# A change to a kernel

A Trainium2 kernel in raw Bass. Each change is traced through the code before it is run; then its result is given, and at the end why.

## The inputs

The reference program's inputs, by name, type and shape:

~~~text
x: float32 [4, 256, 128]
ctx_1024: float32 [4, 256, 128]
mask_Bx1xSxS2_fk1: float32 [4, 1, 256, 256]
mask_Bx1xSxS2_bf1: bool [4, 1, 256, 256]
L0_attn_w_q: float32 [128, 16, 64]
L0_attn_w_k: float32 [128, 16, 64]
L0_attn_w_v: float32 [128, 16, 64]
L0_attn_w_o: float32 [128, 16, 64]
L0_xattn_Wq: float32 [128, 128]
L0_xattn_Wk: float32 [128, 128]
L0_xattn_Wv: float32 [128, 128]
L0_ffn_rhs: float32 [128, 128]
L1_attn_in_proj_w: float32 [512, 128]
L1_attn_conv_w: float32 [256, 1, 4]
L1_attn_conv_b: float32 [256]
L1_attn_x_proj_w: float32 [40, 256]
L1_attn_dt_proj_w: float32 [256, 8]
L1_attn_dt_proj_b: float32 [256]
L1_attn_A_log: float32 [256, 16]
L1_attn_D: float32 [256]
L1_attn_out_proj_w: float32 [128, 256]
L1_attn_conv_b_w: float32 [256, 1, 4]
L1_attn_conv_b_b: float32 [256]
L1_attn_x_proj_b_w: float32 [40, 256]
L1_attn_dt_proj_b_w: float32 [256, 8]
L1_attn_dt_proj_b_b: float32 [256]
L1_attn_A_b_log: float32 [256, 16]
L1_attn_D_b: float32 [256]
L1_xattn_wq: float32 [128, 128]
L1_xattn_bq: float32 [128]
L1_xattn_wk: float32 [128, 128]
L1_xattn_bk: float32 [128]
L1_xattn_wv: float32 [128, 128]
L1_xattn_bv: float32 [128]
L1_xattn_wo: float32 [128, 128]
L1_xattn_bo: float32 [128]
L1_ffn_ln_gamma: float32 [128]
L1_ffn_ln_beta: float32 [128]
L1_ffn_fc1_q: int32 [128, 512]
L1_ffn_fc1_scales: float32 [1, 512]
L1_ffn_fc1_bias: float32 [512]
L1_ffn_fc2_q: int32 [512, 128]
L1_ffn_fc2_scales: float32 [4, 128]
L1_ffn_fc2_bias: float32 [128]
L2_attn_Wq: float32 [128, 128]
L2_attn_Wk: float32 [128, 128]
L2_attn_Wv: float32 [128, 128]
L2_attn_Wg: float32 [128, 128]
L2_attn_Wgk1: float32 [128, 16]
L2_attn_Wgk2: float32 [16, 128]
L2_attn_bgk2: float32 [128]
L2_attn_gamma: float32 [128]
L2_attn_beta: float32 [128]
L2_attn_Wout: float32 [128, 128]
L2_xattn_Wsym: float32 [1, 64]
L2_xattn_Wq: float32 [192, 128]
L2_xattn_bq: float32 [128]
L2_xattn_Wk: float32 [192, 128]
L2_xattn_bk: float32 [128]
L2_xattn_Wv: float32 [192, 128]
L2_xattn_bv: float32 [128]
L2_xattn_Wo: float32 [128, 128]
L2_xattn_bo: float32 [128]
L2_xattn_distance_scale: float32 [1]
L2_xattn_parity_strength: float32 [1]
L2_xattn_localization_length: float32 [1]
L2_ffn_router_w: float32 [8, 128]
L2_ffn_w_gate: float32 [8, 176, 128]
L2_ffn_w_up: float32 [8, 176, 128]
L2_ffn_w_down: float32 [8, 128, 176]
L3_attn_wq: float32 [128, 128]
L3_attn_bq: float32 [128]
L3_attn_wk: float32 [128, 128]
L3_attn_bk: float32 [128]
L3_attn_wv: float32 [128, 128]
L3_attn_bv: float32 [128]
L3_attn_wo: float32 [128, 128]
L3_attn_bo: float32 [128]
L3_attn_rot_cos: float32 [512, 4]
L3_attn_rot_sin: float32 [512, 4]
L3_xattn_Wq: float32 [128, 128]
L3_xattn_Wkv: float32 [16, 128]
L3_xattn_Wc: float32 [128, 128]
L3_ffn_wqkv: float32 [2, 128, 1536]
L3_ffn_q_scale: float32 [2, 64]
L3_ffn_k_scale: float32 [2, 64]
L3_ffn_wo: float32 [2, 512, 128]
L3_ffn_ln_g: float32 [2, 128]
L3_ffn_ln_b: float32 [2, 128]
L3_ffn_w1: float32 [2, 128, 682]
L3_ffn_b1: float32 [2, 682]
L3_ffn_w2: float32 [2, 341, 128]
L3_ffn_b2: float32 [2, 128]
~~~

## The kernel

This version passes the check below. Parts that the changes do not touch are left out, as marked.

~~~python
import math
from contextlib import ExitStack
import numpy as np
import concourse.bass as bass
from concourse import mybir
F32 = mybir.dt.float32
U32 = mybir.dt.uint32
U8 = mybir.dt.uint8
I32 = mybir.dt.int32
ACT = mybir.ActivationFunctionType
ALU = mybir.AluOpType
AX = mybir.AxisListType
P = 128
B = 4
S = 256
T = B * S
# ... lines 17 to 24 left out
        self.nc, self.stack, self.dram, self.fields = nc, stack, dram, fields
# ... lines 26 to 28 left out
        self.bank = [stack.enter_context(nc.psum_tensor(f"bank{i}", [P, HALF], F32)) for i in range(8)]
# ... lines 30 to 37 left out
        return sum(n for g, _, _, n in self.fields.values() if g == group)
    def w(self, name):
        group, at, rows, n = self.fields[name]
        if group == "const":
            return self.const[0:rows, at:at + n]
        assert group == self.group, (group, self.group)
        return self.arena[self.stages.index(group) % 2][0:rows, at:at + n]
# ... lines 45 to 65 left out
        self.eng, self.sem, self.n, self.reg, self.per = eng, sem, 0, None, 0
    def link(self, ins):
        ins.then_inc(self.sem, 1)
        self.n += 1
        if self.reg is None:
            self.eng.wait_ge(self.sem, self.n)
        else:
            self.eng.wait_ge(self.sem, self.reg * self.per + self.n)
# ... lines 74 to 79 left out
def stream(K, tag, jobs, banks=8, dve_first=None, act_last=None, on_pool=None):
# ... lines 81 to 87 left out
        sem = Sems(nc, stack, tag)
        product_done = sem("product_done")
        taken = {"act": sem("taken_by_act"), "dve": sem("taken_by_dve")}
        block = stack.enter_context(nc.Block())
# ... lines 92 to 103 left out
        def _(act):
            for j, (eng, _, _, evacuate) in enumerate(jobs):
                if eng == "act":
                    act.wait_ge(product_done, j + 1)
                    evacuate(K.bank[j % banks]).then_inc(taken["act"], 1)
            if act_last:
                act_last(act)
        if on_pool:
            @block.gpsimd
            def _(pool):
                on_pool(pool)
        @block.vector
        def _(dve):
            K.chain = Chain(dve, sem("dve_own"))
            if dve_first:
                dve_first(dve)
            for j, (eng, _, _, evacuate) in enumerate(jobs):
                if eng == "dve":
                    dve.wait_ge(product_done, j + 1)
                    evacuate(K.bank[j % banks]).then_inc(taken["dve"], 1)
def weights_wait(K, sp, tag):
    i = K.stages.index(tag)
    K.group = tag
# ... lines 127 to 135 left out
        def _(sp):
            weights_wait(K, sp, tag)
def add_and_norm(K, tag, products=None, bias=None, y=None, add=None):
    nc, x = K.nc, K.x
    with ExitStack() as stack:
        sem = Sems(nc, stack, tag)
# ... lines 142 to 145 left out
        rooted, logged, own = sem("rooted"), sem("logged"), sem("dve_own")
        average = K.w("average")
        xh = [x[:, h * HALF:(h + 1) * HALF] for h in range(2)]
        block = stack.enter_context(nc.Block())
# ... lines 150 to 191 left out
def attention(K, tag, H, DH, q, k, v, outT, mask, masked_from, batches=B):
# ... lines 193 to 197 left out
    ident = K.w("ident")
# ... lines 199 to 201 left out
    with ExitStack() as stack:
        sem = Sems(nc, stack, tag)
        def sb(name, shape, dt=F32):
            return stack.enter_context(nc.sbuf_tensor(f"{tag}_{name}", shape, dt))
# ... lines 206 to 211 left out
        recip_done, scaled, turned = sem("recip_done"), sem("scaled"), sem("turned")
        taken = [sem("taken_by_dve"), sem("taken_by_act")]
        pv_done, out_taken = sem("pv_done"), sem("out_taken")
        block = stack.enter_context(nc.Block())
# ... lines 216 to 271 left out
        def _(act):
            def exponentials(i, side):
                act.wait_ge(max_done, 2 * i + side + 1)
                if i >= NB:
                    act.wait_ge(turned, 2 * (i - NB) + 2)
# ... lines 277 to 282 left out
            def take(i):
                act.wait_ge(turned, 2 * i + 2)
                if i >= NT:
                    act.wait_ge(pv_done, i - NT + 1)
                nc.scalar.activation(probsT[:, i % NT, 1], turned_bank[1][:, 0:WIDTH], ACT.Copy).then_inc(taken[1], 1)
# ... lines 288 to 294 left out
        def _(dve):
            nc.vector.tensor_copy(mask_bf[:], mask).then_inc(mask_ready, 1)
# ... lines 297 to 309 left out
            def take(i):
                dve.wait_ge(turned, 2 * i + 1)
                if i >= NT:
                    dve.wait_ge(pv_done, i - NT + 1)
                nc.vector.tensor_copy(probsT[:, i % NT, 0], turned_bank[0][:, 0:WIDTH]).then_inc(taken[0], 1)
            def take_out(i):
                b, g = units[i]
                dve.wait_ge(pv_done, i + 1)
                nc.vector.tensor_copy(outT[:, g, b * S:(b + 1) * S], out_bank[i % 2][:, 0:S]).then_inc(out_taken, 1)
# ... lines 319 to 329 left out
        def _(pool):
            for i in range(NU):
                pool.wait_ge(recip_done, i + 1)
                for sc in range(2):
                    part = probs[:, i % NB, :, columns[sc]]
                    last = nc.gpsimd.tensor_tensor(part, part, rsum[:, i % NB, :, sc:sc + 1].to_broadcast(
                        [P, 2, keys[sc].stop]), ALU.mult)
                last.then_inc(scaled, 1)
BF16 = mybir.dt.bfloat16
H8, DH8, NG8 = 16, 8, 4
# ... lines 340 to 345 left out
    sb = lambda name, shape, dt=F32: K.stack.enter_context(nc.sbuf_tensor(name, shape, dt))
    K.ident_bf, K.minus_rows = sb("ident_bf", [P, P], BF16)[:], sb("minus_rows", [P, 2, P], BF16)
    with nc.Block() as block:
        @block.vector
        def _(dve):
            nc.vector.tensor_copy(K.ident_bf, K.w("ident"))
            nc.vector.tensor_copy(K.minus_rows[:].rearrange("p t c -> p (t c)"), K.w("minus_rows"))
def head_buffers(K):
    sb = lambda name, shape, dt=F32: K.stack.enter_context(K.nc.sbuf_tensor(name, shape, dt))
    K.v_heads = sb("v_heads", [P, 2 * B, NG8, 4, 32])
    K.shiftsT, K.nothing = sb("shiftsT", [P, 2, 2, 2, 64], BF16), sb("nothing", [P, 8])
def clear_head_buffers(K, pool, cleared):
    nc = K.nc
    nc.gpsimd.memset(K.nothing[:], 0.0)
    nc.gpsimd.memset(K.shiftsT[:], 0.0)
    nc.gpsimd.memset(K.v_heads[:], 0.0).then_inc(cleared, 1)
    pool.wait_ge(cleared, 1)
# ... lines 363 to 369 stand in the diff
    SPB = 2 * NG8
    GATHER_AT, SUMS_AT, WARM = SPB + 3, SPB + 5, 4
    with ExitStack() as stack:
        def sb(name, shape, dt=F32):
            return stack.enter_context(nc.sbuf_tensor(f"{tag}_{name}", shape, dt))
        slots = nc.dram_tensor(f"{tag}_slots", (6, DH8, H8, B, 2, S), BF16, kind="Internal").ap()
        parts = [sb("k_parts", [P, 3, T], BF16), sb("q_parts", [P, 3, T], BF16)]
        rest = sb("rest", [P, 2, T])
        rows = sb("rows", [P, 2 * NG8, B, 2, S], BF16)
# ... lines 379 to 388 left out
        sem = Sems(nc, stack, tag)
# ... lines 390 to 392 left out
        stored, rows_in = [sem(f"stored{b}") for b in range(B)], [sem(f"rows_in{b}") for b in range(B)]
# ... lines 394 to 400 left out
        block = stack.enter_context(nc.Block())
# ... lines 402 to 404 left out
        source = (k, q)
# ... lines 406 to 419 left out
        def _(sp):
            for b in range(B):
                if b >= 1:
                    sp.wait_ge(rows_in[b - 1], 16 * 2)
                count = 0
                for part, ready in ((0, rounded), (1, rounded2), (2, split)):
                    for n in (KEYS, QUERIES):
# ... lines 427 to 435 stand in the diff
                                 slots[:, :, 8 * side:8 * side + 8, b].rearrange("s d h n t -> (s d) h (n t)")
                                 ).then_inc(rows_in[b], 16)
        @block.tensor
        def _(pe):
            if masked:
                for at in (1, 3):
                    last = nc.tensor.matmul(shifted_bank[at][:], K.w("ident"), K.x[:, 0:HALF], start=True, stop=True)
# ... lines 443 to 445 left out
                nc.tensor.matmul(out_bank[:], K.w("ident"), K.x[:, 0:HALF], start=True, stop=True)
            def row(n, side, p, c=None):
# ... lines 448 to 543 left out
        def _(act):
# ... lines 545 to 583 left out
            def invert_sums(b):
# ... lines 585 to 589 left out
                nc.scalar.activation(inv[:], inv[:], ACT.Exp, scale=-1.0).then_inc(inverted, 1)
# ... lines 591 to 606 left out
        def _(pool):
# ... lines 608 to 620 left out
            own = 0
            for n in range(NQ):
# ... lines 623 to 631 left out
                pool.wait_ge(pool_own, own + 1)
                nc.gpsimd.tensor_tensor(rest8, peak, part[0], ALU.subtract).then_inc(pool_own, 1)
                pool.wait_ge(pool_own, own + 2)
                nc.gpsimd.tensor_tensor(part[1], rest8, zero, ALU.add).then_inc(pool_own, 1)
                pool.wait_ge(pool_own, own + 3)
# ... lines 637 to 639 left out
        def _(dve):
# ... lines 641 to 664 left out
                last.then_inc(max_done, 1)
            def normalise(b):
                first, last = gathered[:, 0:S], gathered[:, S:2 * S]
                dve.wait_ge(inverted, b + 1)
                nc.vector.scalar_tensor_tensor(out=first, in0=first, scalar=K.w("first_rows"), in1=inv[:],
                                               op0=ALU.mult, op1=ALU.mult)
                nc.vector.scalar_tensor_tensor(out=last, in0=last, scalar=K.w("last_rows"), in1=inv[:],
# ... lines 672 to 680 stand in the diff
                    for side in range(2):
                        maximum(2 * (p + LEAD) + side)
                if p > SUMS_AT and (p - 2 - SUMS_AT) % SPB == 0:
                    normalise((p - 2 - SUMS_AT) // SPB)
            normalise(B - 1)
def halves(ap):
    return [ap[:, h * HALF:(h + 1) * HALF] for h in range(2)]
def copy_job(K, eng, rows, n, pairs, dst):
    def evacuate(bank):
        src = bank[0:rows, 0:n]
# ... lines 691 to 697 left out
def L0_attn(K):
    nc, x = K.nc, K.x
    H, DH = 16, 64
    NG = H // 2
    weights_in(K, "L0_attn")
    with ExitStack() as stack:
        outT = stack.enter_context(nc.sbuf_tensor("L0_attn_outT", [P, NG, T], F32))
        with ExitStack() as inner:
            q, k = (inner.enter_context(nc.sbuf_tensor(f"L0_attn_{n}", [P, NG, T], F32)) for n in "qk")
            v = inner.enter_context(nc.sbuf_tensor("L0_attn_v", [P, 2 * B, H * DH], F32))
            jobs = []
# ... lines 709 to 719 left out
            attention(K, "L0_attn_core", H, DH, q, k, v, outT,
                      mask=K.w("L0_attn.causal").rearrange("p (c m) -> p c m", c=2), masked_from=(0, P))
        add_and_norm(K, "L0_attn_norm", lambda h: [(K.w("L0_attn.wo")[:, g * P:(g + 1) * P],
                                                    outT[:, g, h * HALF:(h + 1) * HALF]) for g in range(NG)])
def L0_xattn(K):
    nc, x, ctx = K.nc, K.x, K.ctx
    weights_in(K, "L0_xattn")
    W = lambda n: K.w("L0_xattn." + n)
    decay = W("decayT").rearrange("p (c s) -> p c s", c=2)
    with ExitStack() as stack:
        def sb(name, shape):
            return stack.enter_context(nc.sbuf_tensor(f"L0_xattn_{name}", shape, F32))
        q, k, v = sb("q", [P, T]), sb("k", [P, T]), sb("v", [P, 2 * B, P])
        turned = sb("turned", [P, 2, 2, HALF])
        kept = sb("kept", [P, B, 2, S])
        with ExitStack() as inner:
            sem = Sems(nc, inner, "L0_xattn_project")
            product_done, turned_done, v_taken = sem("product_done"), sem("turned_done"), sem("v_taken")
            own = sem("dve_own")
# ... lines 739 to 741 left out
            def _(pe):
                for i, (src, w, ws, _, _, _) in enumerate(sides):
                    for h in range(2):
# ... lines 745 to 747 left out
                        last.then_inc(product_done, 1)
                for c4 in range(2):
                    pe.wait_ge(own, 3 * (c4 + 1))
                    for c in range(4):
                        tok = (4 * c4 + c) * P
                        last = nc.tensor.matmul(K.bank[2 * c4][:, c * P:(c + 1) * P], ctx[:, tok:tok + P], W("wv"),
                                                start=True, stop=True)
                    last.then_inc(product_done, 1)
            @block.scalar
            def _(act):
                for c4 in range(2):
                    act.wait_ge(product_done, 4 + c4 + 1)
                    nc.scalar.activation(v[:, 4 * c4:4 * c4 + 4, :], K.bank[2 * c4][:].rearrange(
                        "p (c d) -> p c d", c=4), ACT.Copy).then_inc(v_taken, 1)
# ... lines 762 to 790 left out
def L0_ffn(K):
    nc, x = K.nc, K.x
    weights_in(K, "L0_ffn")
    ident = K.w("ident")
    with ExitStack() as stack:
        def sb(name, shape):
            return stack.enter_context(nc.sbuf_tensor(f"L0_ffn_{name}", shape, F32))
        rows = sb("rows", [P, 2 * B, P])
        ints = sb("ints", [P, 2 * B, P])
        scale = sb("scale", [P, 2 * B])
# ... lines 801 to 812 left out
            own = sem("dve_own")
# ... lines 814 to 846 left out
    ident = K.w("ident")
    W = lambda n: K.w("L1_attn." + n)
    batches = lambda ap: ap.rearrange("p (b s) -> p b s", b=B)
    with ExitStack() as stack:
        def sb(name, shape, scope=stack, dtype=F32):
            return scope.enter_context(nc.sbuf_tensor(f"L1_attn_{name}", shape, dtype))
# ... lines 853 to 857 left out
        rows = [sb(f"rows{d}", [P, T], dtype=BF16) for d in range(2)]
        mirrored = sb("mirrored", [P, T], dtype=BF16)
        select = sb("select", [P, 2 * D_STATE, P], dtype=BF16)
# ... lines 861 to 864 left out
            spare = sb("spare", [P, DC, T], prep)
# ... lines 866 to 884 left out
                    own, convolved = sem("dve_own"), sem("convolved")
# ... lines 886 to 913 left out
                        def _(pool):
                            chain = Chain(pool, sem("pool_own"))
                            chain.link(nc.gpsimd.memset(ones[:], 1.0))
                            for part in (rows[0], rows[1], mirrored):
                                chain.link(nc.gpsimd.memset(part[96:, :], 0.0))
# ... lines 919 to 930 left out
                own, act_own, soft_done, parted = sem("dve_own"), sem("act_own"), sem("soft_done"), sem("parted")
# ... lines 932 to 978 left out
                def _(pool):
                    part_rows(nc.gpsimd, Chain(pool, parted), 0)
                    pool.wait_ge(backward_parted, 1)
                    nc.gpsimd.tensor_copy(batches(mirrored[0:96, :]), batches(rows[1][0:96, :])[:, :, ::-1])
                @block.tensor
                def _(pe):
                    for c in range(DC):
                        pe.wait_ge(added, c + 1)
                        for h in range(2):
                            nc.tensor.matmul(K.bank[4 + 2 * c + h][:], ident, conv[:, c, h * HALF:(h + 1) * HALF],
                                             start=True, stop=False, skip_group_check=True)
# ... lines 990 to 998 left out
                def _(pe):
                    pe.wait_ge(cleared, 1)
                    for j in range(4):
                        last = nc.tensor.matmul(K.bank[4 + j][:], ident, z[:, 0, 0], start=False, stop=True,
                                                skip_group_check=True)
                    last.then_inc(closed, 1)
                @block.vector
                def _(dve):
                    nc.vector.memset(z[:, 0, 0], 0.0).then_inc(cleared, 1)
                    dve.wait_ge(closed, 1)
                    for c in range(DC):
                        for h in range(2):
                            g = gate[:, c, h * HALF:(h + 1) * HALF]
                            nc.vector.tensor_tensor(g, K.bank[4 + 2 * c + h][:], g, ALU.mult)
# ... lines 1013 to 1016 left out
    ident = K.w("ident")
# ... lines 1018 to 1024 left out
        sem = Sems(nc, stack, "L1_attn_scan")
# ... lines 1026 to 1029 left out
        block = stack.enter_context(nc.Block())
# ... lines 1031 to 1146 left out
def head_jobs(K, pairs, bias, dst, scale, eng="dve"):
    jobs = []
# ... lines 1149 to 1167 left out
    W = lambda n: K.w("L1_xattn." + n)
    head_buffers(K)
    with ExitStack() as stack:
        def sb(name, shape, dt=F32):
            return stack.enter_context(nc.sbuf_tensor(f"L1_xattn_{name}", shape, dt))
        q, k, v = sb("q", [P, 1, T]), sb("k", [P, 1, T]), sb("v", [P, 2 * B, P])
        mask, maskT = sb("mask", [P, 2 * B, S]), sb("maskT", [P, 2 * B, S])
        outT = sb("outT", [P, T])
        sem = Sems(nc, stack, "L1_xattn_mask")
# ... lines 1177 to 1179 left out
            def _(sp):
                sp.dma_start(mask[:], K.dram["mask_added"]).then_inc(mask_in, 16)
                sp.dma_start(maskT[:], K.dram["mask_addedT"]).then_inc(mask_in, 16)
                weights_wait(K, sp, "L1_xattn")
# ... lines 1184 to 1197 left out
def norm_core(K, tag, src, dst, scale=None, shift=None):
    nc = K.nc
    with ExitStack() as stack:
        sem = Sems(nc, stack, tag)
# ... lines 1202 to 1204 left out
        var_done, rooted, own, logged = sem("var_done"), sem("rooted"), sem("dve_own"), sem("logged")
        average = K.w("average")
        block = stack.enter_context(nc.Block())
        @block.tensor
        def _(pe):
            for h in range(2):
                nc.tensor.matmul(K.bank[2 + h][:], K.w("centre"), halves(src)[h], start=True, stop=True
                                 ).then_inc(centred, 1)
            for h in range(2):
                pe.wait_ge(squared, h + 1)
                nc.tensor.matmul(K.bank[4 + h][:], average, square[:, h], start=True, stop=True).then_inc(var_done, 1)
# ... lines 1216 to 1228 left out
        def _(dve):
            chain = Chain(dve, own)
            for h in range(2):
                d = halves(dst)[h]
                dve.wait_ge(rooted, h + 1)
                chain.link(nc.vector.tensor_tensor(d, K.bank[2 + h][:], inv_std[:, h], ALU.mult))
                if scale is not None:
                    nc.vector.tensor_scalar(d, d, scale, shift, ALU.mult, ALU.add)
# ... lines 1237 to 1241 left out
    W = lambda n: K.w("L1_ffn." + n)
    with ExitStack() as stack:
        def sb(name, shape, dt=F32):
            return stack.enter_context(nc.sbuf_tensor(f"L1_ffn_{name}", shape, dt))
# ... lines 1246 to 1253 left out
            def _(sp):
                sp.dma_start(w1q[:], K.dram["fc1_q"]).then_inc(in_, 16)
                sp.dma_start(w2q[:], K.dram["fc2_q"]).then_inc(in_, 16)
            @block.vector
            def _(dve):
                chain = Chain(dve, own)
                dve.wait_ge(in_, 32)
                nc.vector.tensor_scalar(w1[:], w1q[:], 128.0, None, ALU.subtract)
                nc.vector.scalar_tensor_tensor(out=w2[:], in0=w2q[:], scalar=128.0, in1=W("fc2_scales"),
                                               op0=ALU.subtract, op1=ALU.mult)
        norm_core(K, "L1_ffn_pre", x, n, W("ln_gamma"), W("ln_beta"))
        jobs = []
# ... lines 1266 to 1280 left out
    W = lambda n: K.w("L2_attn." + n)
    RANK = 16
    with ExitStack() as stack:
        def sb(name, shape):
            return stack.enter_context(nc.sbuf_tensor(f"L2_attn_{name}", shape, F32))
# ... lines 1286 to 1297 left out
            own, act_own, soft_done, logged, decayed = (sem(n) for n in ("dve_own", "act_own", "soft_done", "logged",
                                                                         "decayed"))
            block = inner.enter_context(nc.Block())
            @block.scalar
            def _(act):
                chain = Chain(act, act_own)
                chain.link(nc.scalar.activation(o[:], gate[:], ACT.Abs))
                chain.link(nc.scalar.activation(o[:], o[:], ACT.Exp, scale=-1.0))
                nc.scalar.activation(o[:], o[:], ACT.Ln, bias=1.0).then_inc(soft_done, 1)
                act.wait_ge(logged, 1)
                nc.scalar.activation(gate[:], gate[:], ACT.Exp, scale=1 / 16.0).then_inc(decayed, 1)
            @block.vector
            def _(dve):
                dve.wait_ge(soft_done, 1)
                nc.vector.scalar_tensor_tensor(out=gate[:], in0=gate[:], scalar=0.0, in1=o[:], op0=ALU.min,
                                               op1=ALU.subtract).then_inc(logged, 1)
                dve.wait_ge(decayed, 1)
                nc.vector.memset(gate[:].rearrange("p (b s) -> p b s", b=B)[:, :, 0:1], 0.0)
# ... lines 1316 to 1363 left out
            def _(dve):
                nc.vector.tensor_tensor(o[:], o[:], outgate[:], ALU.mult)
# ... lines 1366 to 1368 left out
    W = lambda n: K.w("L2_xattn." + n)
    with ExitStack() as stack:
        def sb(name, shape, dt=F32):
            return stack.enter_context(nc.sbuf_tensor(f"L2_xattn_{name}", shape, dt))
        q, k, v = sb("q", [P, 1, T]), sb("k", [P, 1, T]), sb("v", [P, 2 * B, P])
        outT = sb("outT", [P, T])
        mask, keep = sb("mask", [P, 2 * B, S]), sb("keep", [P, 2 * B, S], U8)
        maskT, keepT = sb("maskT", [P, 2 * B, S]), sb("keepT", [P, 2 * B, S], U8)
        bias, near = sb("bias", [P, 2, S]), sb("near", [P, 1])
        sym = sb("sym", [P, 2 * S])
        sem = Sems(nc, stack, "L2_xattn_mask")
        mask_in, near_done, own, sym_done = sem("mask_in"), sem("near_done"), sem("dve_own"), sem("sym_done")
        with nc.Block() as block:
            @block.sync
            def _(sp):
                sp.dma_start(keep[:], K.dram["mask_kept"]).then_inc(mask_in, 16)
                sp.dma_start(keepT[:], K.dram["mask_keptT"]).then_inc(mask_in, 16)
                weights_wait(K, sp, "L2_xattn")
        with nc.Block() as block:
            @block.scalar
            def _(act):
                nc.scalar.activation(near[:], W("localization_length"), ACT.Exp, scale=-1.0).then_inc(near_done, 1)
            @block.vector
            def _(dve):
                nc.vector.tensor_scalar(sym[:], W("odd"), W("wsym"), None, ALU.mult)
# ... lines 1394 to 1420 left out
def L2_ffn(K):
    nc, x = K.nc, K.x
    weights_in(K, "L2_ffn")
    W = lambda n: K.w("L2_ffn." + n)
    E, M = 8, 8 * 176 // P
    ident = K.w("ident")
    with ExitStack() as stack:
        def sb(name, shape, dt=F32):
            return stack.enter_context(nc.sbuf_tensor(f"L2_ffn_{name}", shape, dt))
        probs, top = sb("probs", [P, 2 * B, E]), sb("top", [P, 2 * B, E])
        place, placef = sb("place", [P, 2 * B, E], U32), sb("placef", [P, 2 * B, E])
# ... lines 1432 to 1441 left out
            own, shifted, exp_done, cleared = sem("dve_own"), sem("shifted"), sem("exp_done"), sem("cleared")
            block = inner.enter_context(nc.Block())
            @block.scalar
            def _(act):
                act.wait_ge(shifted, 1)
                nc.scalar.activation(probs[:], probs[:], ACT.Exp).then_inc(exp_done, 1)
# ... lines 1448 to 1482 left out
            def _(pool):
                nc.gpsimd.memset(parts[:], 0.0).then_inc(cleared, 1)
                nc.gpsimd.tensor_copy(spread[:], W("spread"))
        stream(K, "L2_ffn_turn", [
            ("dve", 96, [(c * P, P, [(parts[:, 4 * c4 + c].rearrange("p r e -> p (r e)"), K.ident_bf)])
                         for c in range(4)],
             lambda bank, c4=c4: nc.vector.tensor_copy(halves(partsT)[c4], bank[0:96, :])) for c4 in range(2)])
        with ExitStack() as inner:
            sem = Sems(nc, inner, "L2_ffn_experts")
            up_done, silu_done, own, hidden_done, down_done = (sem(n) for n in (
# ... lines 1493 to 1517 left out
            def _(act):
                for j in range(len(items)):
                    act.wait_ge(up_done, j + 1)
                    if j >= 2:
                        act.wait_ge(hidden_done, j - 1)
                    nc.scalar.activation(silu[:, j % 2], K.bank[3 * (j % 2)][:], ACT.Silu).then_inc(silu_done, 1)
            @block.vector
            def _(dve):
                chain = Chain(dve, own)
                for j in range(len(items)):
                    dve.wait_ge(silu_done, j + 1)
                    if j >= 2:
                        dve.wait_ge(down_done, j - 1)
                    hj = hidden[:, j % 2]
# ... lines 1532 to 1638 stand in the diff
    weights_in(K, "L3_xattn")
    W = lambda n: K.w("L3_xattn." + n)
    ident = K.w("ident")
    KV = P + DH8
    with ExitStack() as stack:
        def sb(name, shape, dt=F32):
            return stack.enter_context(nc.sbuf_tensor(f"L3_xattn_{name}", shape, dt))
        q, k, v = sb("q", [P, 1, T]), sb("k", [P, 1, T]), sb("v", [P, 2 * B, P])
        outT = sb("outT", [P, T])
        with ExitStack() as prep:
            def sbp(name, shape, dt=F32):
                return prep.enter_context(nc.sbuf_tensor(f"L3_xattn_{name}", shape, dt))
            probe, kv = sbp("probe", [P, T]), sbp("kv", [P, 2 * B, KV])
            top, place, placef = sbp("top", [P, 2 * B, 8]), sbp("place", [P, 2 * B, 8], U32), sbp("placef", [P, 2 * B])
            scores = sbp("scores", [P, 2 * B, S])
            pick, pickT = sbp("pick", [P, 2 * B, S]), sbp("pickT", [P, 2 * B, S])
            jobs = [copy_job(K, "act", P, HALF, [(W("wq"), halves(x)[h])], halves(probe)[h]) for h in range(2)]
# ... lines 1656 to 1665 left out
            with ExitStack() as inner:
                own = Sems(nc, inner, "L3_xattn_pick")("own")
# ... lines 1668 to 1704 left out
        def _(dve):
            nc.vector.tensor_copy(dst[0:hp], K.x[0:hp])
        @block.gpsimd
        def _(pool):
            nc.gpsimd.memset(db[hp:, :, 0:1], 0.0)
            nc.gpsimd.tensor_copy(db[hp:, :, 1:], xb[hp:, :, 0:S - 1])
def add_to_x(K, tag, products, bias=None):
# ... lines 1712 to 1717 left out
def L3_ffn(K, layer):
# ... lines 1719 to 1721 left out
    NG = H // 2
    HM = 3
    weights_in(K, tag)
    W = lambda n: K.w(f"{tag}.{n}")
    with ExitStack() as stack:
        def sb(name, shape, scope=stack):
            return scope.enter_context(nc.sbuf_tensor(f"{tag}_{name}", shape, F32))
# ... lines 1729 to 1732 left out
                def _(dve):
                    nc.vector.tensor_copy(K.x0[:], x[:])
        shifted = sb("shifted", [P, T])
        outT = sb("outT", [P, NG, T])
        shift_tokens(K, tag + "_shift", shifted)
        with ExitStack() as attn:
            q, k = sb("q", [P, NG, T], attn), sb("k", [P, NG, T], attn)
            v = sb("v", [P, 2 * B, H * DH], attn)
            with ExitStack() as inner:
                sem = Sems(nc, inner, tag + "_qk")
                product_done, squared, norm_done, rooted = (sem(n) for n in ("product_done", "squared", "norm_done",
                                                                             "rooted"))
                own, turned, summed, finished = sem("dve_own"), sem("turned"), sem("summed"), sem("finished")
                bounded, logged = sem("bounded"), sem("logged")
                v_done, v_taken = sem("v_done"), sem("v_taken")
# ... lines 1748 to 1768 left out
                        nc.tensor.matmul(K.bank[6 + p % 2][:], shifted[:, p * P:(p + 1) * P], W("wv"),
                                         start=True, stop=True).then_inc(v_done, 1)
# ... lines 1771 to 1834 left out
                def _(pool):
                    for j in range(len(items)):
                        pool.wait_ge(turned, j + 1)
                        nc.gpsimd.tensor_tensor(part[:, j % 4, 0], part[:, j % 4, 0], part[:, j % 4, 1], ALU.add
                                                ).then_inc(summed, 1)
# ... lines 1840 to 1845 left out
        with ExitStack() as ff:
# ... lines 1847 to 1849 left out
            stream(K, tag + "_gates", [
                ("act", P, [(0, HALF, [(w1(HM + m), halves(shifted)[h])])],
                 lambda bank, m=m, h=h: nc.scalar.activation(gelu[:, m, at(h)], bank[:], ACT.Gelu,
                                                             bias=W("b1")[:, HM + m:HM + m + 1]))
# ... lines 1854 to 1867 left out
def decoder(nc, dram, fields, stages):
    with ExitStack() as stack:
        K = Core(nc, stack, dram, fields, stages)
        io = stack.enter_context(nc.semaphore("io"))
        Sems.start(nc)
        with nc.Block() as block:
            @block.sync
            def _(sp):
                sp.dma_start(K.x[:], dram["x"]).then_inc(io, 16)
                K.prefetch(sp, 0)
                sp.dma_start(K.const[:], dram["pack_const"]).then_inc(io, 16)
                sp.wait_ge(io, 32)
# ... lines 1880 to 1882 left out
        with nc.Block() as block:
            @block.sync
            def _(sp):
                sp.dma_start(dram["out"], K.x[:]).then_inc(io, 16)
                sp.wait_ge(io, 48)
def constants():
    f = np.float32
    row, col = np.arange(P)[:, None], np.arange(S)[None, :]
# ... lines 1891 to 1901 left out
    half_idx = np.arange(0, 64, 2, dtype=f)
    inv_freq = f(1.0) / f(10000.0) ** (half_idx / f(64))
    t = np.arange(S, dtype=f)
    freqs = (t[:, None] * inv_freq[None, :]).astype(np.float64)
    base = (half_idx + f(0.4 * 64)) / f(1.4 * 64)
    scale = base[None, :] ** ((t - S // 2) / f(32.0))[:, None]
    sign = np.repeat(np.array([-1, 1], f), 32)
    for side, sc in (("q", scale), ("k", f(1.0) / scale)):
        for n, fn, sg in (("cos", np.cos, 1), ("sin", np.sin, sign)):
# ... lines 1911 to 1921 stand in the diff
    base = (np.arange(0, P, 2, dtype=f) + f(0.4 * P)) / f(1.4 * P)
    pos = np.arange(S, dtype=f)
    scale = base[None, :] ** (pos[:, None] / f(512.0))
    freqs = f(1.0) / f(10000.0) ** (np.arange(half, dtype=f) / f(half))
    angle = (pos[:, None] * freqs[None, :]).astype(np.float64)
    sign = np.tile(np.array([-1, 1], f), half)[:, None]
    c = {}
    for side, sc in (("q", scale), ("k", f(1.0) / scale)):
# ... lines 1930 to 1940 left out
def parameters(i):
# ... lines 1942 to 1944 left out
    row, col = np.arange(P)[:, None], np.arange(S)[None, :]
# ... lines 1946 to 1968 left out
    column = lambda a: a.reshape(-1, 1)
    rows = lambda a: np.broadcast_to(a.reshape(1, -1), (P, a.size))
# ... lines 1971 to 1992 left out
    for n in ("distance_scale", "parity_strength", "localization_length"):
        p["L2_xattn." + n] = rows(i["L2_xattn_" + n])
    for n in ("gate", "up"):
        p["L2_ffn.w_" + n] = i["L2_ffn_w_" + n].reshape(-1, P).T
    p["L2_ffn.w_down"] = chunks(i["L2_ffn_w_down"].transpose(0, 2, 1).reshape(-1, P))
    p["L2_ffn.router"] = i["L2_ffn_router_w"].T
    p["L2_ffn.expert"] = np.broadcast_to(np.arange(8, dtype=np.float32), (P, 8))
    p["L2_ffn.spread"] = np.repeat(np.tile(np.eye(32, 8, dtype=np.float32), (3, 1)), 176, 1)
    pair = np.arange(P) ^ 1
# ... lines 2002 to 2017 stand in the diff
    wkv = i["L3_xattn_Wkv"].T
    p["L3_xattn.wkv"] = np.concatenate([np.repeat(wkv[:, :DH8], H8, 1), wkv[:, DH8:]], 1)
    p["L3_xattn.wc"] = i["L3_xattn_Wc"].T
    p["L3_xattn.position"] = np.broadcast_to(np.arange(S, dtype=np.float32), (P, S))
    for l in range(2):
        g, wqkv = f"L3_ffn{l}.", i["L3_ffn_wqkv"][l]
        other = np.arange(1024) ^ 32
        p[g + "wqk"], p[g + "wqk_swapped"], p[g + "wv"] = wqkv[:, :1024], wqkv[:, other], wqkv[:, 1024:]
# ... lines 2026 to 2032 left out
        wide = lambda a: np.concatenate([a, np.zeros((a.shape[0], 3 * P - hid), a.dtype)], 1)
# ... lines 2034 to 2054 left out
        at = sum(b.shape[1] for b in packs[group])
# ... lines 2056 to 2079 left out
~~~

## The check

Each version is built for the chip and then run in the instruction-level simulator with its race detector on. The run must end, and the outputs must be finite and agree with the reference within bounds. A version can fail by a data race, a semaphore race, a deadlock, NaN or inf, wrong values, a read of memory that it has not written, or a refusal by the build. The simulator fills memory that was never written with NaN and refuses most reads of bytes that still belong to an earlier tile.

## Change 1, to the kernel above

~~~diff
--- before.py
+++ after.py
@@ -363,7 +363,7 @@
     for j in range(NG8):
         at = DH8 * ((j + 2) % NG8)
         nc.gpsimd.memset(K.v_heads[:, :, j, :, at:at + DH8], 1.0)
-def attention8(K, tag, q, k, v, out, mask=None, maskT=None, by_feature=False):
+def attention8(K, tag, q, k, v, out, mask=None, maskT=None, regrouped=False):
     nc = K.nc
     masked = mask is not None
     NP, NQ, LEAD = 2 * NG8 * B, NG8 * B, 6
@@ -427,9 +427,16 @@
                         sp.wait_ge(ready, 2 * b + n + 1)
                         src = parts[n][:, part, tokens(b)]
                         for at in (SLOTS_K, SLOTS_Q)[n][part]:
-                            dst = slots[at, :, :, b, n].rearrange("s d h t -> (d h) s t")
-                            sp.dma_start(dst, src.unsqueeze(1).to_broadcast([P, dst.shape[1], S])).then_inc(stored[b], 16)
-                            count += 1
+                            if regrouped:
+                                for slot in range(6)[at]:
+                                    sp.dma_start(slots[slot, :, :, b, n].rearrange("d h t -> h d t"), src
+                                                 ).then_inc(stored[b], 16)
+                                    count += 1
+                            else:
+                                dst = slots[at, :, :, b, n].rearrange("s d h t -> (d h) s t")
+                                sp.dma_start(dst, src.unsqueeze(1).to_broadcast([P, dst.shape[1], S])
+                                             ).then_inc(stored[b], 16)
+                                count += 1
                 sp.wait_ge(stored[b], 16 * count)
                 for side in range(2):
                     sp.dma_start(rows[side_rows(side), :, b].rearrange("p h n t -> p h (n t)"),
@@ -672,9 +679,9 @@
                                                op0=ALU.mult, op1=ALU.mult).then_inc(scaled, 1)
                 dve.wait_ge(scaled, b + 1)
                 dst = out[:, tokens(b)]
-                if by_feature:
-                    dst = dst.rearrange("p (r f) -> p f r", f=16)
-                    first, last = (ap.rearrange("p (f r) -> p f r", f=16) for ap in (first, last))
+                if regrouped:
+                    dst = dst.rearrange("p (r fq f4) -> p f4 fq r", fq=4, f4=4)
+                    first, last = (ap.rearrange("p (f4 fq r) -> p f4 fq r", fq=4, f4=4) for ap in (first, last))
                 nc.vector.tensor_tensor(dst, first, last, ALU.add).then_inc(out_done, 1)
             for p in range(-LEAD, NP):
                 if p + LEAD < NP:
@@ -1532,107 +1539,128 @@
                     chain.link(nc.vector.tensor_tensor(hj, silu[:, j % 2], K.bank[3 * (j % 2) + 1][:], ALU.mult))
                     nc.vector.tensor_tensor(hj, hj, K.bank[3 * (j % 2) + 2][:], ALU.mult).then_inc(hidden_done, 1)
         add_and_norm(K, "L2_ffn_norm", y=[K.bank[6 + h][:] for h in range(2)])
-def regroup(K, tag, sources, wide, compact, slots):
+def regroup(K, q, k, v):
     nc = K.nc
-    xj = K.x[:].rearrange("p (bg j r) -> p j bg r", j=4, r=16)
-    jobs = [(n, f) for n in "qkv" for f in range(16)]
+    W = lambda n: K.w("L3_attn." + n)
+    order = "vkq"
+    x_of = K.x[:].rearrange("p (bn j r) -> p j bn r", j=4, r=16)
+    scale = 1 / math.sqrt(DH8)
     with ExitStack() as stack:
-        sem = Sems(nc, stack, tag)
-        product_done, taken = sem("product_done"), [sem("taken_by_act"), sem("taken_by_dve")]
-        stored, compacted = {n: sem("stored_" + n) for n in "qkv"}, sem("compacted")
+        sb = lambda n, shape: stack.enter_context(nc.sbuf_tensor(f"L3_attn_{n}", shape, F32))
+        turned_w = {n: sb("turned_w" + n, [P, P]) for n in "qk"}
+        turned_b = {n: sb("turned_b" + n, [P, 4]) for n in "qk"}
+        spare, spare_b = sb("spare", [P, P]), sb("spare_b", [P, 4])
+        sin_row, sin_col = sb("sin_row", [P, P]), sb("sin_col", [P, 1])
+        packed = {n: sb("packed_" + n, [P, B, 4, 4, 16]) for n in order}
+        vT = sb("vT", [P, T])
+        heads = {"q": q, "k": k, "v": vT}
+        weight = {"q": turned_w["q"][:], "k": turned_w["k"][:], "v": W("wv")}
+        bias = {"q": turned_b["q"][:], "k": turned_b["k"][:], "v": W("bv")}
+        sem = Sems(nc, stack, "L3_attn_regroup")
+        own, turned = sem("dve_own"), sem("weights_turned")
+        product_done, packed_act, packed_dve = sem("product_done"), sem("packed_by_act"), sem("packed_by_dve")
+        select_done, heads_act, heads_dve = sem("select_done"), sem("heads_by_act"), sem("heads_by_dve")
+        v_done = sem("v_done")
         block = stack.enter_context(nc.Block())
-        def placed(i):
-            n, f = jobs[i]
-            return wide[n][:].rearrange("p n (b f r) -> p n b f r", b=B, f=16)[:, :, :, f, :]
-        def source(i):
-            return K.bank[i % 8][:, 0:S].rearrange("p (b n r) -> p n b r", b=B, n=4)
+        def pack_source(n, fq):
+            return K.bank[2 * order.index(n) + fq // 2][:, fq % 2 * S:(fq % 2 + 1) * S].rearrange(
+                "p (g r) -> p g r", r=16)
+        def pack_target(n, fq):
+            return packed[n][:, :, :, fq].rearrange("p b n r -> p (b n) r")
+        select_bank = {"k": K.bank[6:8], "q": K.bank[0:2], "v": K.bank[2:4]}
+        def head_source(n, half):
+            return select_bank[n][half][:].rearrange("p (f b t) -> p f b t", f=2, b=B)
+        def head_target(n, half):
+            return heads[n][:].rearrange("p (b f t) -> p f b t", b=B, f=4)[:, 2 * half:2 * half + 2]
         @block.tensor
         def _(pe):
-            for i, (n, f) in enumerate(jobs):
-                if i >= 8:
-                    pe.wait_ge(taken[i % 2], (i - 8) // 2 + 1)
-                for j in range(4):
-                    last = nc.tensor.matmul(K.bank[i % 8][32 * j:32 * j + 32, 0:S],
-                                            sources[n][0][:, f * 32:(f + 1) * 32], xj[:, j], start=True, stop=True)
-                last.then_inc(product_done, 1)
+            for n in order:
+                if n != "v":
+                    pe.wait_ge(turned, 1 + "kq".index(n))
+                for fq in range(4):
+                    bank = K.bank[2 * order.index(n) + fq // 2]
+                    for j in range(4):
+                        last = nc.tensor.matmul(bank[32 * j:32 * j + 32, fq % 2 * S:(fq % 2 + 1) * S],
+                                                weight[n][:, 32 * fq:32 * fq + 32], x_of[:, j], start=True, stop=True)
+                    last.then_inc(product_done, 1)
+            for n, by_act, by_dve in (("k", 6, 2), ("q", 8, 4), ("v", 4, 0)):
+                pe.wait_ge(packed_act, by_act)
+                if by_dve:
+                    pe.wait_ge(packed_dve, by_dve)
+                for f4 in range(4):
+                    for g in range(4):
+                        last = nc.tensor.matmul(
+                            select_bank[n][f4 // 2][32 * g:32 * g + 32, f4 % 2 * S:(f4 % 2 + 1) * S],
+                            W("select")[:, 32 * f4:32 * f4 + 32], packed[n][:, :, g].rearrange("p b f r -> p b (f r)"),
+                            start=True, stop=True)
+                    if f4 % 2 == 1:
+                        last.then_inc(select_done, 1)
+            pe.wait_ge(heads_act, 3)
+            pe.wait_ge(heads_dve, 3)
+            for c in range(2 * B):
+                last = nc.tensor.matmul(K.bank[4 + c // 4][:, c % 4 * P:(c % 4 + 1) * P], vT[:, c * P:(c + 1) * P],
+                                        K.w("ident"), start=True, stop=True)
+                if c % 4 == 3:
+                    last.then_inc(v_done, 1)
         @block.scalar
         def _(act):
-            for i in range(0, len(jobs), 2):
-                n, f = jobs[i]
-                act.wait_ge(product_done, i + 1)
-                nc.scalar.activation(placed(i), source(i), ACT.Identity, bias=sources[n][1][:, f:f + 1]
-                                     ).then_inc(taken[0], 1)
+            def pack(n, fq):
+                act.wait_ge(product_done, 4 * order.index(n) + fq + 1)
+                nc.scalar.activation(pack_target(n, fq), pack_source(n, fq), ACT.Identity,
+                                     bias=bias[n][:, fq:fq + 1]).then_inc(packed_act, 1)
+            for fq in range(4):
+                pack("v", fq)
+            for n in "kq":
+                for fq in range(2):
+                    pack(n, fq)
+            for i, n in enumerate("kqv"):
+                act.wait_ge(select_done, 2 * i + 1)
+                nc.scalar.activation(head_target(n, 0), head_source(n, 0), ACT.Copy).then_inc(heads_act, 1)
+            act.wait_ge(v_done, 1)
+            nc.scalar.activation(v[:, 0:4, :], K.bank[4][:].rearrange("p (c d) -> p c d", c=4), ACT.Copy)
         @block.vector
         def _(dve):
-            for i in range(1, len(jobs), 2):
-                n, f = jobs[i]
-                dve.wait_ge(product_done, i + 1)
-                nc.vector.tensor_scalar(placed(i), source(i), sources[n][1][:, f:f + 1], None, ALU.add
-                                        ).then_inc(taken[1], 1)
-        @block.sync
-        def _(sp):
-            for at, n in enumerate("qkv"):
-                for side in range(2):
-                    sp.wait_ge(taken[side], 8 * (at + 1))
-                for j in range(4):
-                    sp.dma_start(slots[n].rearrange("(n j) d t -> j d n t", j=4)[j],
-                                 wide[n][32 * j:32 * j + DH8, :, :]).then_inc(stored[n], 16)
-            for n in "qkv":
-                sp.wait_ge(stored[n], 16 * 4)
-                sp.dma_start(compact[n], slots[n].rearrange("h d t -> (h d) t" if n == "v" else "h d t -> d h t")
-                             ).then_inc(compacted, 16)
-            sp.wait_ge(compacted, 16 * 3)
+            chain = Chain(dve, own)
+            by_16 = lambda ap: ap.unsqueeze(1).to_broadcast([P, 16, DH8])
+            nc.vector.tensor_tensor(sin_col[:], W("sin_col"), W("sign_col"), ALU.mult)
+            chain.link(nc.vector.tensor_tensor(sin_row[:], W("sin_row"), W("sign_row"), ALU.mult))
+            for n in "kq":
+                w, b = turned_w[n], turned_b[n]
+                nc.vector.tensor_tensor(spare[:], W(f"w{n}_swapped"), sin_row[:], ALU.mult)
+                nc.vector.tensor_tensor(w[:], W(f"w{n}"), W("cos_row"), ALU.mult)
+                chain.link(nc.vector.tensor_scalar(spare_b[:], W(f"b{n}_swapped"), sin_col[:], None, ALU.mult))
+                last = nc.vector.scalar_tensor_tensor(out=b[:], in0=W(f"b{n}"), scalar=W("cos_col"), in1=spare_b[:],
+                                                      op0=ALU.mult, op1=ALU.add)
+                if n == "q":
+                    chain.link(last)
+                    last = nc.vector.tensor_scalar(b[:], b[:], scale, None, ALU.mult)
+                    chain.link(nc.vector.tensor_tensor(w[:], w[:], spare[:], ALU.add))
+                    nc.vector.tensor_scalar(w[:], w[:], scale, None, ALU.mult).then_inc(turned, 1)
+                else:
+                    nc.vector.tensor_tensor(w[:], w[:], spare[:], ALU.add).then_inc(turned, 1)
+                    dve.wait_ge(turned, 1)
+            dve.wait_ge(turned, 2)
+            for n in "kq":
+                for fq in (2, 3):
+                    dve.wait_ge(product_done, 4 * order.index(n) + fq + 1)
+                    nc.vector.tensor_scalar(pack_target(n, fq), pack_source(n, fq), bias[n][:, fq:fq + 1], None,
+                                            ALU.add).then_inc(packed_dve, 1)
+            for i, n in enumerate("kqv"):
+                dve.wait_ge(select_done, 2 * i + 2)
+                nc.vector.tensor_copy(head_target(n, 1), head_source(n, 1)).then_inc(heads_dve, 1)
+            dve.wait_ge(v_done, 2)
+            nc.vector.tensor_copy(v[:, 4:8, :], K.bank[5][:].rearrange("p (c d) -> p c d", c=4))
 def L3_attn(K):
-    nc, x = K.nc, K.x
+    nc = K.nc
     weights_in(K, "L3_attn")
     W = lambda n: K.w("L3_attn." + n)
-    ident = K.w("ident")
     with ExitStack() as stack:
         def sb(name, shape):
             return stack.enter_context(nc.sbuf_tensor(f"L3_attn_{name}", shape, F32))
         outT, v = sb("outT", [P, T]), sb("v", [P, 2 * B, P])
         q, k = sb("q", [P, T]), sb("k", [P, T])
-        with ExitStack() as prep:
-            sbp = lambda n, shape: prep.enter_context(nc.sbuf_tensor(f"L3_attn_{n}", shape, F32))
-            wide = {n: sbp("wide_" + n, [P, NG8, T]) for n in "qkv"}
-            vT = sbp("vT", [P, T])
-            wr = {n: sbp("w" + n, [P, NG8 * P]) for n in "qk"}
-            br = {n: sbp("b" + n, [P, 16]) for n in "qk"}
-            spare, spare_b = sbp("spare", [P, NG8 * P]), sbp("spare_b", [P, 16])
-            sin_row, sin_col = sbp("sin_row", [P, 32]), sbp("sin_col", [P, 1])
-            with ExitStack() as inner:
-                own = Sems(nc, inner, "L3_attn_rotate")("own")
-                block = inner.enter_context(nc.Block())
-                @block.vector
-                def _(dve):
-                    chain = Chain(dve, own)
-                    chain.link(nc.vector.tensor_tensor(sin_row[:], W("sin_row"), W("sign_row"), ALU.mult))
-                    chain.link(nc.vector.tensor_tensor(sin_col[:], W("sin_col"), W("sign_col"), ALU.mult))
-                    for n in "qk":
-                        scale = 1 / math.sqrt(DH8)
-                        g32 = lambda ap: ap.rearrange("p (g d) -> p g d", d=32)
-                        wide16 = lambda ap: ap.unsqueeze(1).to_broadcast([P, 16, 32])
-                        chain.link(nc.vector.tensor_tensor(g32(spare[:]), g32(W(f"w{n}_swapped")), wide16(sin_row[:]),
-                                                           ALU.mult))
-                        chain.link(nc.vector.tensor_tensor(g32(wr[n][:]), g32(W(f"w{n}")), wide16(W("cos_row")), ALU.mult))
-                        chain.link(nc.vector.tensor_tensor(wr[n][:], wr[n][:], spare[:], ALU.add))
-                        if n == "q":
-                            chain.link(nc.vector.tensor_scalar(wr[n][:], wr[n][:], scale, None, ALU.mult))
-                        chain.link(nc.vector.tensor_scalar(spare_b[:], W(f"b{n}_swapped"), sin_col[:], None, ALU.mult))
-                        chain.link(nc.vector.scalar_tensor_tensor(out=br[n][:], in0=W(f"b{n}"), scalar=W("cos_col"),
-                                                                  in1=spare_b[:], op0=ALU.mult, op1=ALU.add))
-                        if n == "q":
-                            chain.link(nc.vector.tensor_scalar(br[n][:], br[n][:], scale, None, ALU.mult))
-            slots = {n: nc.dram_tensor(f"L3_attn_{n}_heads", (H8, DH8, T), F32, kind="Internal").ap() for n in "qkv"}
-            regroup(K, "L3_attn_regroup", {"q": (wr["q"], br["q"]), "k": (wr["k"], br["k"]), "v": (W("wv"), W("bv"))},
-                    wide, {"q": q[:], "k": k[:], "v": vT[:]}, slots)
-            stream(K, "L3_attn_vturn", [
-                (("act", "dve")[c4], P, [(c * P, P, [(vT[:, (4 * c4 + c) * P:(4 * c4 + c + 1) * P], ident)])
-                                         for c in range(4)],
-                 lambda bank, c4=c4: (nc.scalar.copy if c4 == 0 else nc.vector.tensor_copy)(
-                     v[:, 4 * c4:4 * c4 + 4, :], bank[:].rearrange("p (c d) -> p c d", c=4)))
-                for c4 in range(2)])
-        attention8(K, "L3_attn_core", q, k, v, outT, by_feature=True)
+        regroup(K, q, k, v)
+        attention8(K, "L3_attn_core", q, k, v, outT, regrouped=True)
         add_and_norm(K, "L3_attn_norm", lambda h: [(W("wo"), halves(outT)[h])], bias=W("bo"))
 def L3_xattn(K):
     nc, x, ctx = K.nc, K.x, K.ctx
@@ -1911,11 +1939,6 @@
             one = np.concatenate([fn(freqs).astype(f) * sc] * 2, 1) * sg
             c[f"{n}_l{side}"] = np.tile(one.astype(f), (1, 2)).T
     return c
-def padded_heads(w):
-    k = w.shape[0]
-    wide = np.zeros((k, NG8, 4, 32), w.dtype)
-    wide[:, :, :, :DH8] = w.reshape(k, NG8, 4, DH8)
-    return wide.reshape(k, NG8 * P)
 def retention_constants():
     f = np.float32
     half = P // 2
@@ -2002,16 +2025,19 @@
     angles = {n: i["L3_attn_rot_" + n][S] for n in ("cos", "sin")}
     for n in "qkv":
         w, b = i["L3_attn_w" + n].T, i["L3_attn_b" + n][None]
-        regrouped = lambda b: np.tile(padded_heads(b).reshape(16, 32), (1, 4)).T
-        p["L3_attn.w" + n], p["L3_attn.b" + n] = padded_heads(w), regrouped(b)
+        by_group = lambda b: np.tile(b.reshape(4, 32), (1, 4)).T
+        p["L3_attn.w" + n], p["L3_attn.b" + n] = w, by_group(b)
         if n != "v":
-            p[f"L3_attn.w{n}_swapped"], p[f"L3_attn.b{n}_swapped"] = padded_heads(w[:, pair]), regrouped(b[:, pair])
+            p[f"L3_attn.w{n}_swapped"], p[f"L3_attn.b{n}_swapped"] = w[:, pair], by_group(b[:, pair])
     for n, a in angles.items():
-        row = np.zeros(32, np.float32)
-        row[0:DH8] = np.repeat(a, 2)
-        p[f"L3_attn.{n}_row"], p[f"L3_attn.{n}_col"] = rows(row), column(np.tile(row, 4))
-    sign = np.tile(np.array([-1, 1], np.float32), 16)
-    p["L3_attn.sign_row"], p["L3_attn.sign_col"] = rows(sign), column(np.tile(sign, 4))
+        row = np.tile(np.repeat(a, 2), 16)
+        p[f"L3_attn.{n}_row"], p[f"L3_attn.{n}_col"] = rows(row), column(row)
+    sign = np.tile(np.array([-1, 1], np.float32), 64)
+    p["L3_attn.sign_row"], p["L3_attn.sign_col"] = rows(sign), column(sign)
+    place = np.arange(P)
+    p["L3_attn.select"] = np.concatenate([np.where(
+        (place[:, None] // 32 * 8 + place[:, None] % 8 == np.arange(32)) & (place[:, None] % 32 // 8 == f4), 1, 0
+        ).astype(np.float32) for f4 in range(4)], 1)
     p["L3_attn.wo"], p["L3_attn.bo"] = i["L3_attn_wo"].T, column(i["L3_attn_bo"])
     p["L3_xattn.wq"] = i["L3_xattn_Wq"].T
     p["L3_xattn.wq_by_depth"] = i["L3_xattn_Wq"].T[:, by_depth]
~~~

### Trace

**Step 1. The hunks in order.**
- `attention8` signature: `by_feature` becomes `regrouped`.
- Stores to `slots`: with `regrouped`, one DMA per slot, `"d h t -> h d t"`; `count` and `stored[b]` are touched.
- `normalise`: the output permutation changes from `(r f)` to `(r fq f4)`.
- `regroup`: rewritten. It uses banks 0 to 7, new tiles `turned_w*`, `turned_b*`, `spare*`, `sin_*`, `packed_*`, `vT`, and semaphores `own`, `turned`, `product_done`, `packed_act`, `packed_dve`, `select_done`, `heads_act`, `heads_dve`, `v_done`.
- `L3_attn`: `wide`, the DRAM slots, the rotate block and the `vturn` stream go.
- Constants: `padded_heads` is removed; weights are 128 wide; `L3_attn.select` is new.

**Step 2. Slot stores.** Does `range(6)[at]` give slot numbers? The old line `slots[at, :, :, b, n].rearrange("s d h t -> ...")` keeps a dimension `s`, so `at` is a slice and the range yields integers. Each DMA adds 16 and `count` rises by one, so `16 * count` matches. The destination is 16 x 8 x 256 and `src` is 128 x 256: equal element counts, partition p = 8h + d. The `sp.wait_ge(stored[b], 16 * count)` line closes the read that follows.

**Step 3. Output permutation.** The time index inside a batch is 64·f4 + 16·fq + r on the source side and 16·r + 4·fq + f4 on the destination. For f4 = 1, fq = 2, r = 3: source 64 + 32 + 3 = 99, destination 48 + 8 + 1 = 57. Feature group f = 4·fq + f4 = 9 and 16·3 + 9 = 57, as the old `(r f)` form gave. The destination needs three free dimensions, which fits the three-dimensional patterns of a two-tensor VectorE instruction.

**Step 4. Turning the weights on DVE.** `sin_col` goes first, `sin_row` is linked: `own` = 1. For k, `spare` and `w` are issued, then `spare_b` is linked, `own` = 2; the queue is in order, so the wait covers all three. `b` reads `spare_b`, `w + spare` increments `turned` to 1, and `dve.wait_ge(turned, 1)` precedes the rewriting of `spare` for q. For q: `spare_b` makes `own` 3, `b` makes it 4, `w + spare` makes it 5, then the scaled `w` gives `turned` = 2. `b` scaled comes earlier in the queue. PE waits for 1 before k and 2 before q. Every producer is covered.

**Step 5. Values through packing and selecting.** In `x_of`, token = 64·bn + 16·j + r. Product (fq, j) writes partitions 32j to 32j+31 for features 32·fq on. `by_group` gives bias `b[32fq + c]` at partition 32j + c, column fq, which agrees. `select` for f4 maps partition 32j + 8f4 + d to row 8j + d. With g as n, the output partition is 32g + 8j + d = 8(4g + j) + d, that is 8·head + d. `head_target` puts f4 in its 64-column piece. This is the order Step 2 stores and Step 3 undoes.

**Step 6. Bank reuse between phases.** Select for k writes banks 6 and 7, unused in the block before that. Select for q writes 0 and 1: `packed_act` >= 8 means the four v packs are done. Select for v writes 2 and 3: k's packs were awaited through 6 and 2. The v turn writes 4 and 5 after the q packs at 8 and 4. The final matmuls wait for `heads_act` 3 and `heads_dve` 3, so `vT` is complete. `select_done` fires only at odd f4, when the whole bank is written; `v_done` fires only at c = 3 and 7. These reuses hold.

**Step 7. Banks within the product phase.** Can PE still be writing a bank that another engine reads? The bank is `2 * order.index(n) + fq // 2`, and the increment is after every fq: `last.then_inc(product_done, 1)`.
- First trip, n = v, fq = 0: PE writes bank 0 columns 0 to 255, quadrants 0 to 3, and sets `product_done` to 1.
- Second trip, fq = 1: bank 0 again, columns 256 to 511, the same four quadrants. Before it PE has no wait; for v even the `turned` wait is skipped.
- ACT's first pack: `act.wait_ge(product_done, 4 * order.index(n) + fq + 1)` is `>= 1`. It then reads `pack_source("v", 0)`, bank 0 columns 0 to 255 on 128 partitions.

So ACT is released exactly when PE goes on into the second half of bank 0. No semaphore orders that read against PE's four matmuls for fq = 1.

**Step 8. Do disjoint columns save it?** The bytes do not overlap. The Trainium skill's PSUM page says that two engines on one bank and quadrant collide even at disjoint columns, that hardware raises `PSUM_COLLISION` instead of arbitrating, and that the guard must be by bank and quadrant. All four quadrants are shared here, so no quadrant separation helps.

**Step 9. Other trips of the same kind.** Middle trip, k: fq = 0 and 1 share bank 2 (ACT released at 5 while PE writes fq = 1), and fq = 2 and 3 share bank 3 (DVE released at 7 while PE writes fq = 3). Last, q: bank 4 at 9 and bank 5 at 11. ACT and DVE themselves are kept in different banks for k and q. The removed code put each job in its own bank, `K.bank[i % 8][:, 0:S]`, and waited on `taken` before reusing it, so that protection is gone with it.

**Step 10. Remaining places.** Deadlock: v products need nothing, `turned` comes from DVE before its first PE wait, and the pack counts 6/2, 8/4 and 4/0 are all reached, so the waits end. Semaphores each have one incrementing engine. Space shrinks: three `wide` tiles of 32 KiB per partition go, while the three `packed` tiles take 4 KiB each. The deleted DMAs took `stored` and `compacted` waits with them and nothing still reads their DRAM slots. `by_16` is unused.

**Step 11. Weighing.** Addresses, values, counts and lifetimes close. What stays open is the unordered PE write and ACT or DVE read in one PSUM bank during packing, first at bank 0 between v's fq = 1 matmuls and the pack of v's fq = 0. It exists on every schedule as a missing order, and the timing makes overlap natural, since PE continues at once. The forecast is a data race reported as a PSUM bank conflict; the remaining doubt is whether the detector counts disjoint columns of one bank.

Verdict before the run: it fails with a data race (chance of passing: 23 in 100).

### Result

The version failed with a data race.

~~~text
PsumBankConflict: PSUM bank conflict (core 0): Activation READ(bank0) and the earlier PE WRITE(bank0) both use PSUM bank 0, partitions 0-31, and nothing orders them: the earlier instruction is PE instruction #2812 and engine Activation is only synchronized with PE instructions through #2811.
Prior Instruction I-10427 :  PE Matmult out=[dt.float32@bank0_set+256:[[512, 32], [1, 256]]] in=[dt.float32@x_set:[[1024, 128], [64, 16], [1, 16]], dt.float32@weights1_set+560:[[4237, 128], [1, 32]]] start_tensor_calc=True stop_tensor_calc=True tile_size=(128, 32) tile_position=(0, 0) 
Current Instruction I-10539 : ACT Activation wait:S[L3_attn_regroup_product_done]>=1 out=[dt.float32@L3_attn_packed_v_set:[[1024, 128], [64, 16], [1, 16]]] in=[dt.float32@bank0_set:[[512, 128], [1, 256]], dt.float32@weights1_set+656:[[4237, 128], [1, 1]], 1, 0] func=ActivationFunctionType.Identity  update:S[L3_attn_regroup_packed_by_act]++1
~~~

## Trying a fix

Step 7, with Step 9's later trips, already found this: the ACT wait `product_done>=1` reaches PE only through #2811, while #2812 is v's first `fq` = 1 matmul, writing bank 0 from column 256. Each pack must wait for both `fq` products of its bank.

~~~diff
--- before.py
+++ after.py
@@ -1606,5 +1606,5 @@
         def _(act):
             def pack(n, fq):
-                act.wait_ge(product_done, 4 * order.index(n) + fq + 1)
+                act.wait_ge(product_done, 4 * order.index(n) + 2 * (fq // 2) + 2)
                 nc.scalar.activation(pack_target(n, fq), pack_source(n, fq), ACT.Identity,
                                      bias=bias[n][:, fq:fq + 1]).then_inc(packed_act, 1)
@@ -1643,5 +1643,5 @@
             for n in "kq":
                 for fq in (2, 3):
-                    dve.wait_ge(product_done, 4 * order.index(n) + fq + 1)
+                    dve.wait_ge(product_done, 4 * order.index(n) + 4)
                     nc.vector.tensor_scalar(pack_target(n, fq), pack_source(n, fq), bias[n][:, fq:fq + 1], None,
                                             ALU.add).then_inc(packed_dve, 1)
~~~

ACT now waits for 2 and 4 in v, 6 in k and 10 in q; DVE waits for 8 and 12. Each count is the last product of the bank read, and later writes to banks 0 to 5 already follow the packs. PE reaches 12 without waiting for a pack, so no cycle arises, and no space is added. The remaining risk is a second fault in the new slot stores or permutations, which this early stop may have hidden. Chance of passing: 88 in 100.

The patched version passed the check.

The run confirms that the patched waits order every pack after the last product of its bank, and that no second fault shows in the simulator; the patched version was not run on a chip. The patch cures the fault. It gives up the overlap between packing a bank's first half and PE filling its second. The DVE hunk was not tested alone, but banks 3 and 5 need it: the old waits for 7 and 11 left PE's `fq` = 3 matmuls unordered with the packs of `fq` = 2. No other printed place needs mending.

## Why change 1 failed

The rule that decides the case is that two engines need an order per PSUM bank and quadrant, whatever the columns. It stands in the message and in the Trainium skill's PSUM page. Before the change each job had its own bank, and `taken` guarded its reuse.

On a chip. The fault would do harm where the accesses overlap: that page measures TensorE writes against ScalarE reads at disjoint columns as `PSUM_COLLISION`, mostly with wrong data read.

The trace in hindsight. Steps 7 and 8 decided it: the increment per fq, two groups per bank, and the bank-and-quadrant rule. Step 9 recounts correctly: 5 and 7 for k, 9 and 11 for q.

Step 10 is false in "three `wide` tiles of 32 KiB per partition": `[P, NG8, T]` in F32 is 4 x 1024 x 4 bytes, or 16 KiB. Its conclusion that space shrinks is untouched.

The result settles the doubt left in Step 11, whether disjoint columns of one bank count: they do. The patched version's pass supports Step 6's bank reuse and the value and deadlock steps in the simulator. No second fault was named.

To carry over. When a change packs two matmul results into one PSUM bank, check every write that shares a bank and quadrant with another engine's read, whatever its columns. Within one Block, each such write must either be covered by the count the reader waits for, or itself wait until that read is done.
